# A change to a kernel

A Trainium2 kernel in raw Bass. Each change is traced through the code before it is run; then its result is given, and at the end why.

## The inputs

From the reference program:

~~~python
kernel_name = 'mk_vit_tower_cls_d2_tok_img1024_r4_7b53d7'
~~~

The reference program's inputs, by name, type and shape:

~~~text
x: float32 [16, 3, 96, 96]
cls_tok: float32 [1, 1, 256]
L0_tok_W: float32 [256, 768]
L0_tok_b: float32 [256]
L0_tok_cls_token: float32 [1, 1, 256]
L0_tok_pos_embedding: float32 [1, 37, 256]
L0_attn_x_r: float32 [256]
L0_attn_x_w: float32 [256]
L0_attn_x_k: float32 [256]
L0_attn_x_v: float32 [256]
L0_attn_x_a: float32 [256]
L0_attn_x_g: float32 [256]
L0_attn_k_k: float32 [256]
L0_attn_k_a: float32 [256]
L0_attn_r_k: float32 [16, 16]
L0_attn_W_r: float32 [256, 256]
L0_attn_W_k: float32 [256, 256]
L0_attn_W_v: float32 [256, 256]
L0_attn_W_o: float32 [256, 256]
L0_attn_w_lora_a: float32 [256, 64]
L0_attn_w_lora_b: float32 [64, 256]
L0_attn_w_lora_bias: float32 [256]
L0_attn_a_lora_a: float32 [256, 64]
L0_attn_a_lora_b: float32 [64, 256]
L0_attn_a_lora_bias: float32 [256]
L0_attn_g_lora_a: float32 [256, 128]
L0_attn_g_lora_b: float32 [128, 256]
L0_attn_g_lora_bias: float32 [256]
L0_attn_gn_weight: float32 [256]
L0_attn_gn_bias: float32 [256]
L0_ffn_ln1_g: float32 [256]
L0_ffn_ln1_b: float32 [256]
L0_ffn_w1: float32 [1024, 256]
L0_ffn_b1: float32 [1024]
L0_ffn_ln2_g: float32 [1024]
L0_ffn_ln2_b: float32 [1024]
L0_ffn_w2: float32 [256, 1024]
L0_ffn_b2: float32 [256]
L1_attn_Wq: float32 [256, 256]
L1_attn_Wk: float32 [256, 256]
L1_attn_Wv: float32 [256, 256]
L1_attn_Wo: float32 [256, 256]
L1_attn_bo: float32 [256]
L1_attn_adaptive_threshold: float32 []
L1_ffn_w_router: float32 [16, 256]
L1_ffn_gate_up_proj: float32 [16, 256, 1024]
L1_ffn_down_proj: float32 [16, 512, 256]
L1_ffn_w_gate: float32 [512, 256]
L1_ffn_w_up: float32 [512, 256]
L1_ffn_w_down: float32 [256, 512]
~~~

## The kernel

This version passes the check below. Parts that the changes do not touch are left out, as marked.

~~~python
from contextlib import ExitStack
import concourse.bass as bass
from concourse import mybir
P = 128
B = 16
T = 38
D = 256
NT = 5
NP = NT * P
NTOK = B * T
TPT = P // B
GT = 4
NH, HD = 16, 16
KD = D // P
KP = 768 // P
HID = 1024
KH = HID // P
NE, F = 16, 512
KF = F // P
KEEP = T // 2
C = 80
RING = 4
XTRA = -(-(NTOK // (C + 1)) // RING) * RING
TRASH = (NE + XTRA) * C
EPS = 1e-5
EXP_MINUS_HALF = 0.6065306597126334
NEG = -3.0e38
PA, PW, PB, PK, PV, PR = range(6)
NV = 6
HG = 8
CW = D // HG
ST = 2 * HD * HD
ROW = HG * NV * CW
F32 = mybir.dt.float32
I32 = mybir.dt.int32
ALU = mybir.AluOpType
ACT = mybir.ActivationFunctionType
X = mybir.AxisListType.X
MIX, LN1G, LN1B, B1, LN2G, LN2B, NPV = 0, 10, 12, 14, 22, 30, 38
C_E, C_VALID, C_TROW, C_K, C_HM, C_PADROW, NCST = 0, 16, 21, 26, 34, 42, 47
KK_, KA_, RK_, GNW, GNB = range(5)
class Link:
    def __init__(self, eng, sem):
        self.eng, self.sem, self.n = eng, sem, 0
    def __call__(self, ins):
        self.n += 1
        ins.then_inc(self.sem, 1)
        self.eng.wait_ge(self.sem, self.n)
def pipeline(eng, stages, count, unroll, peel):
    last = max(lag for _, lag in stages)
    assert peel % unroll == 0 and count % unroll == 0 and peel >= last
    for k in range(peel):
        for fn, lag in stages:
            if k >= lag:
                fn(k - lag, (k - lag) % unroll)
    with eng.Fori(peel // unroll, count // unroll) as i:
        for u in range(unroll):
            for fn, lag in stages:
                fn(i * unroll + (u - lag), (u - lag) % unroll)
    for k in range(count, count + last):
        for fn, lag in stages:
            if k - lag < count:
                fn(k - lag, (k - lag) % unroll)
def pipeline_rings(eng, stages, more):
    for k in range(RING):
        for fn, lag in stages:
            if k >= lag:
                fn(k - lag, k - lag)
    with eng.Fori(1, more + NE // RING) as i:
        for u in range(RING):
            for fn, lag in stages:
                fn(i * RING + (u - lag), (u - lag) % RING)
    for k in range(max(lag for _, lag in stages)):
        for fn, lag in stages:
            if k < lag:
                fn(more * RING + (NE + k - lag), (k - lag) % RING)
def scan_groups(j, group):
    for g in range(j * TPT // GT, min((j + 1) * TPT, T + GT - 1) // GT):
        group(g, min(GT, T - g * GT))
def build(nc, a, out):
    with ExitStack() as ctx:
        def sb(name, shape, dt=F32):
            return ctx.enter_context(nc.sbuf_tensor(name, shape, dt))
        def sem(name):
            return ctx.enter_context(nc.semaphore(name))
        def dram(name, shape):
            return nc.dram_tensor(name, shape, F32, kind="Internal").ap()
        psum = ctx.enter_context(nc.psum_tensor("psum", [P, 8 * 512], F32))
        def ps(bank, lo, hi, rows=P):
            return psum[0:rows, bank * 512 + lo:bank * 512 + hi]
        packed_dram = dram("packed_dram", [NP, ROW])
        o_dram = dram("o_dram", [NP, D])
        v_dram = dram("v_dram", [NP, D])
        xs_dram = dram("xs_dram", [TRASH + P, D])
        ys_dram = dram("ys_dram", [TRASH + P, D])
        ident, tri, ones = sb("ident", [P, P]), sb("tri", [P, P]), sb("ones", [P, P])
        neghalf = sb("neghalf", [P, NH])
        cst = sb("cst", [P, NCST])
# ... lines 99 to 123 left out
        r2 = sb("r2", [P, 10240])
        def carve(region, at, *shape):
            n = 1
            for s in shape:
                n *= s
            v = region[:, at:at + n]
            if len(shape) == 1:
                return v
            names = ["x", "y", "z", "w"][:len(shape)]
            return v.rearrange(f"p ({' '.join(names)}) -> p {' '.join(names)}",
                               **dict(zip(names, shape)))
# ... lines 135 to 153 left out
        hgT, sqT = carve(r2, 0, KH, NP), carve(r2, KH * NP, KH, NP)
        qT, kT = carve(r2, 0, KD, B * T), carve(r2, 1216, KD * B * T)
        qm = carve(r2, 2432, 2, 864)
        wk1, wk2 = carve(r2, 4160, 5, T), carve(r2, 4350, 5, T)
        ex, keep, pm = carve(r2, 4540, 2, 5, T), carve(r2, 4920, 2, 5, T), carve(r2, 5300, 2, 5, T)
# ... lines 159 to 202 left out
        LOADED = 16 * TPT
# ... lines 204 to 217 left out
        qm_zero, qm_ready, sc_mm, sc_ready, nb_ready, keep_ready, exp_ready, pm_ready, rinv_ready, pn_ready = [
            sem(n) for n in ("qm_zero", "qm_ready", "sc_mm", "sc_ready", "nb_ready", "keep_ready", "exp_ready",
                             "pm_ready", "rinv_ready", "pn_ready")]
# ... lines 221 to 237 left out
        SCAN_DVE, SCAN_POOL = 6, 3
        GROUPS = -(-T // GT)
        STEPS = [min(TPT, T - TPT * j) for j in range(NT)]
        sr_flat = sr[:].rearrange("p s u x -> p (s u x)")
        def tcol(t, v):
            return scan_in[:, bass.ds(t * (NV * CW) + v * CW, CW)].rearrange("p (h j) -> p h j", h=2)
        def along_i(v):
            return v.unsqueeze(2).broadcast_to([P, 2, HD, HD])
        def along_j(v):
            return v.unsqueeze(3).broadcast_to([P, 2, HD, HD])
        def s4(v):
            return v.rearrange("p (h i j) -> p h i j", h=2, i=HD)
        def wgu_src(e):
            return a["gate_up"][e].rearrange("(k p) n -> p k n", p=P)
        def wdn_src(e):
            return a["down"][e].rearrange("(k p) n -> p k n", p=P)
        block = ctx.enter_context(nc.Block())
        @block.sync
        def _(sp):
            def load_patches(j):
                lo, hi = max(2 * B, j * P), min(NTOK, (j + 1) * P)
                src = a["xT"][:, KP * (lo - 2 * B):KP * (hi - 2 * B)]
                sp.dma_start(xT[:, :, lo:hi], src.rearrange("p (k n) -> p k n", k=KP)).then_inc(l_x[j], 16)
            load_patches(0)
            sp.dma_start(tokw, a["tokw"].rearrange("p (k n) -> p k n", k=KP)).then_inc(l_emb, 16)
# ... lines 263 to 307 left out
            def fetch_o(j):
                steps = STEPS[j]
                sp.wait_ge(o_copied, -(-(j * TPT + steps) // GT) + 1)
                src = o_scan[:, j * TPT * CW:(j * TPT + steps) * CW].rearrange("p (t c) -> p t c", t=steps)
                sp.dma_start(o_dram[j * P:j * P + steps * B].rearrange("(t b) (h c) -> (b h) t c", b=B, h=HG), src)\
                  .then_inc(o_out, 16)
                sp.wait_ge(o_out, 16 * (j + 1))
                sp.wait_ge(xT_mm, j + 1)
                sp.dma_start(xn_tok[0:steps * B, j], o_dram[j * P:j * P + steps * B]).then_inc(o_loaded, 16)
            repack(0)
            for buf, first, end in ((xs_dram, 0, TRASH + P), (ys_dram, NE * C, TRASH + P)):
                for lo in range(first, end, P):
                    hi = min(lo + P, end)
                    sp.dma_start(buf[lo:hi], a["zero"][0:hi - lo]).then_inc(zero_out, 16)
            repack(1)
            repack(2)
# ... lines 324 to 331 left out
            def load_w(e, s):
                sp.dma_start(wgu[:, s], wgu_src(e)).then_inc(w_loaded[s], 16)
                sp.dma_start(wdn[:, s], wdn_src(e)).then_inc(w_loaded[s], 16)
# ... lines 335 to 341 left out
            def load_v(n, s):
                if not isinstance(n, int) or n >= 2:
                    sp.wait_ge(pv_mm, n - 1)
                sp.dma_start(vS[0:T, s], v_img[n]).then_inc(v_loaded[s], 16)
            pipeline(sp, [(load_v, 0)], B, 2, 2)
            sp.wait_ge(ctl_ready, 1)
            more = sp.value_load(ctl[0:1, NE + XTRA:NE + XTRA + 1], min_val=0, max_val=XTRA // RING)
            for j in range(NT):
                sp.wait_ge(xs_out[j], 16)
            def load_x(e, s):
                if not isinstance(e, int) or e >= RING:
                    sp.wait_ge(ex_mm, e - RING + 1)
                sp.dma_start(xsS[0:C, s], xs_dram[bass.ds(e * C, C)]).then_inc(x_loaded[s], 16)
            def load_next(e, s):
                if not isinstance(e, int) or e >= RING:
                    expert = sp.value_load(ctl[0:1, bass.ds(e, 1)], min_val=0, max_val=NE - 1)
                    sp.wait_ge(y_mm, e - RING + 1)
                    load_w(expert, s)
            def store_y(e, s):
                sp.wait_ge(ys_ready, e + 1)
                sp.dma_start(ys_dram[bass.ds(e * C, C)], ysS[0:C, s % 2]).then_inc(ys_out[s % 2], 16)
            pipeline_rings(sp, [(load_x, 0), (load_next, 0), (store_y, 3)], more)
            for j in range(NT):
                sp.wait_ge(res_ready, j + 1)
                n = min(P, NTOK - j * P)
                sp.dma_start(out[j * P:j * P + n], xn_tok[0:n, j]).then_inc(stored, 16)
            sp.wait_ge(stored, 16 * NT)
        @block.tensor
        def _(pe):
            mm = nc.tensor.matmul
            def layer(dst, lhs, rhs, chunks, inc=None):
                for k in range(chunks):
                    ins = mm(dst, lhs(k), rhs(k), start=(k == 0), stop=(k == chunks - 1))
                return ins
            def turn(s, j):
                pe.wait_ge(xn_ready, NT * s + j + 1)
                if NT * s + j >= 2:
                    pe.wait_ge(xT_ready, NT * s + j - 1)
                for k in range(KD):
                    ins = nc.tensor.transpose(ps(j % 2, 256 + k * P, 256 + (k + 1) * P),
                                              xn_tok[:, j, k * P:(k + 1) * P], ident[:])
                ins.then_inc(xT_mm, 1)
            pe.wait_ge(consts_set, 2)
            def abs_row_of(i, bank, k0, kn):
                pe.wait_ge(abs_sum, i + 1)
                for k in range(kn):
                    ins = mm(ps(bank, k * P, (k + 1) * P, 1), absum[:, k0 + k:k0 + k + 1], ident[:],
                             start=True, stop=True)
                ins.then_inc(abs_row, 1)
            def abs_to_all(i, bank):
                pe.wait_ge(abs_one, i + 1)
                mm(ps(bank, 0, 1), ones[0:1, :], tern[0:1, 3 * i:3 * i + 1], start=True, stop=True)\
                    .then_inc(abs_all, 1)
            pe.wait_ge(l_emb, 16 * 6)
            for j in range(NT):
                pe.wait_ge(l_x[j], 16)
                if j >= 2:
                    pe.wait_ge(h_ready, j - 1)
                dst = ps(j % 2, 0, D)
                for k in range(KP):
                    mm(dst, xT[:, k, j * P:(j + 1) * P], tokw[:, k], start=(k == 0), stop=False)
                mm(dst, selT[0:40, j * P:(j + 1) * P], table[0:40], start=False, stop=True).then_inc(emb_mm, 1)
            pe.wait_ge(l_cst, 32)
            pe.wait_ge(h_ready, NT)
            for j in range(NT):
                turn(0, j)
            def project(j):
                if j == 0:
                    pe.wait_ge(l_rw, 16 * 7)
                pe.wait_ge(mix_ready, j + 1)
                if j >= 2:
                    pe.wait_ge(k_packed, j - 1)
                    pe.wait_ge(rv_packed, j - 1)
                    pe.wait_ge(lora_ready, j - 1)
                m = mix[:, j % 2]
                layer(ps(2 + j % 2, 0, D), lambda k: m[:, 0, k], lambda k: w4[:, 0, k], KD)
                layer(ps(2 + j % 2, D, 2 * D), lambda k: m[:, 2, k], lambda k: w4[:, 1, k], KD)
                layer(ps(4 + j % 2, 0, D), lambda k: m[:, 3, k], lambda k: w4[:, 2, k], KD)
                layer(ps(4 + j % 2, D, D + P, 64), lambda k: lora_a[:, k, 0:64], lambda k: m[:, 1, k], KD)
                layer(ps(4 + j % 2, D + P, D + 2 * P, 64), lambda k: lora_a[:, k, 64:128], lambda k: m[:, 4, k], KD)\
                    .then_inc(proj_mm, 1)
            def lora_out(j):
                pe.wait_ge(lora_ready, j + 1)
                if j >= 2:
                    pe.wait_ge(a_ready, j - 1)
                ins = mm(ps(6 + j % 2, 0, D), lwT[0:65, j % 2], wlb[:], start=True, stop=True)
                if j < 2:
                    ins.then_inc(o_mm, 1)
                mm(ps(6 + j % 2, D, 2 * D), laT[0:65, j % 2], alb[:], start=True, stop=True).then_inc(z_mm, 1)
            def scan_out(j):
                def group(g, steps):
                    pe.wait_ge(scan_dve, g * (GT * SCAN_DVE) + (steps * SCAN_DVE + 2))
                    pe.wait_ge(o_copied, g + 1)
                    src = sr_flat[:, bass.ds((g - j * TPT // GT) * (GT * ST), steps * ST)]
                    src = src.rearrange("p (x j) -> p j x", j=HD)
                    for jj in range(HD):
                        ins = mm(ps(0, 0, steps * CW), ident[:], src[:, jj], start=(jj == 0), stop=(jj == HD - 1))
                    ins.then_inc(o_mm, 1)
                scan_groups(j, group)
            def gate_turn():
                for j in range(NT):
                    pe.wait_ge(rv_packed, j + 1)
                    pe.wait_ge(a_ready, NT)
                    pe.wait_ge(w_packed, NT)
                    if j >= 2:
                        pe.wait_ge(rT_ready, j - 1)
                    for k in range(KD):
                        ins = nc.tensor.transpose(ps(6 + j % 2, k * P, (k + 1) * P),
                                                  g_tok[:, j, k * P:(k + 1) * P], ident[:])
                    ins.then_inc(rT_mm, 1)
            def gate_hidden():
                pe.wait_ge(rT_ready, NT)
                pe.wait_ge(lora_ready, NT)
                for lo, hi in ((0, 512), (512, NP)):
                    ins = layer(psum[:, 4 * 512 + lo:4 * 512 + hi], lambda k: lora_a[:, k, P:2 * P],
                                lambda k: rT[:, k, lo:hi], KD)
                ins.then_inc(ga_mm, 1)
            def gate():
                pe.wait_ge(sg_ready, 1)
                pe.wait_ge(l_mid, 48)
                for j in range(NT):
                    if j >= 2:
                        pe.wait_ge(g_ready, j - 1)
                    mm(ps(6 + j % 2, 0, D), sgT[:, j * P:(j + 1) * P], glb[:], start=True, stop=False)
                    mm(ps(6 + j % 2, 0, D), ones[0:1, :], brow[0:1, 0], start=False, stop=True).then_inc(g_mm, 1)
            project(0)
            lora_out(0)
            project(1)
            lora_out(1)
            project(2)
            lora_out(2)
            scan_out(0)
            project(3)
            lora_out(3)
            scan_out(1)
            project(4)
            lora_out(4)
            scan_out(2)
            gate_turn()
            scan_out(3)
            gate_hidden()
            scan_out(4)
            pe.wait_ge(k_packed, NT)
            abs_row_of(0, 2, 0, KD)
            abs_to_all(0, 2)
            gate()
            for j in range(NT):
                pe.wait_ge(y_ready, j + 1)
                if j >= 2:
                    pe.wait_ge(yT_ready, j - 1)
                for k in range(KD):
                    ins = nc.tensor.transpose(ps(1 + j % 2, 256 + k * P, 256 + (k + 1) * P),
                                              xn_tok[:, j, k * P:(k + 1) * P], ident[:])
                ins.then_inc(yT_mm, 1)
                pe.wait_ge(yT_ready, j + 1)
                if j >= 2:
                    pe.wait_ge(h_ready, NT + j - 1)
                layer(ps(3 + j % 2, 0, D), lambda k: xnT[:, k, B + j * P:B + (j + 1) * P],
                      lambda k: w4[:, 3, k], KD).then_inc(wo_mm, 1)
            for j in range(NT):
                turn(1, j)
            pe.wait_ge(xT_ready, 2 * NT)
            pe.wait_ge(h_ready, 2 * NT)
            pe.wait_ge(tern_ready, 1)
            for m in range(KH):
                if m == 1:
                    pe.wait_ge(g_ready, NT)
                    abs_row_of(1, 6, KD, KH)
                if m == 2:
                    abs_to_all(1, 6)
                if m == 5:
                    pe.wait_ge(tern_ready, 2)
                    for c, col in ((0, LN2G), (1, LN2B)):
                        ins = layer(ps(6 + c, 0, D, 1), lambda k: pvec[:, col + k:col + k + 1],
                                    lambda k: w2t[:, k], KH)
                    ins.then_inc(rows2_mm, 1)
                if m == 6:
                    pe.wait_ge(rows2_set, 1)
                    for c in range(2):
                        ins = mm(ps(6, c * D, (c + 1) * D), ones[0:1, :], row2[0:1, c], start=True, stop=True)
                    ins.then_inc(bc2_mm, 1)
                if m >= 3:
                    pe.wait_ge(f1_ready, m - 2)
                base = 2 * (m % 3) * 512
                for lo, hi in ((0, 512), (512, NP)):
                    ins = layer(psum[:, base + lo:base + hi], lambda k: w1t[:, k, m * P:(m + 1) * P],
                                lambda k: xnT[:, k, B + lo:B + hi], KD)
                ins.then_inc(f1_mm, 1)
            pe.wait_ge(f1_ready, KH)
            pe.wait_ge(bc2_set, 1)
            pe.wait_ge(sqsum_ready, 1)
            for j in range(NT):
                if j >= 2:
                    pe.wait_ge(h_ready, 2 * NT + j - 1)
                layer(ps(6 + j % 2, 0, D + 1), lambda k: hgT[:, k, j * P:(j + 1) * P], lambda k: w2g[:, k], KH)
                mm(ps(6 + j % 2, 300, 301), sqT[:, 0, j * P:(j + 1) * P], ones[:, 0:1], start=True, stop=True)\
                    .then_inc(f2_mm, 1)
            for j in range(NT):
                turn(2, j)
            pe.wait_ge(xT_ready, 3 * NT)
            pe.wait_ge(h_ready, 3 * NT)
            for w in range(2):
                for m in range(KD):
                    base = 2 * (1 + w * KD + m if w * KD + m < 3 else 1) * 512
                    if w * KD + m == 3:
                        pe.wait_ge(q_ready, 1)
                    for lo, hi in ((0, 512), (512, NP)):
                        ins = layer(psum[:, base + lo:base + hi], lambda k: wat[:, w, k, m * P:(m + 1) * P],
                                    lambda k: xnT[:, k, B + lo:B + hi], KD)
                    ins.then_inc(q_mm, 1)
            for j in range(NT):
                if j >= 2:
                    pe.wait_ge(v_ready, j - 1)
                layer(ps(j % 2, 0, D), lambda k: xnT[:, k, B + j * P:B + (j + 1) * P],
                      lambda k: wat[:, 2, k], KD).then_inc(v_mm, 1)
            pe.wait_ge(q_ready, 4)
            pe.wait_ge(v_ready, NT)
            def plain(dst):
                mm(dst, ones[0:1, 0:64], ones[0:1, 0:1], start=True, stop=True)
            def scores(n, s):
                pe.wait_ge(qm_ready, n + 1)
                if not isinstance(n, int) or n >= 2:
                    pe.wait_ge(sc_ready, n - 1)
                for tile, parts in enumerate((
                        ((0, 0, 64),), ((128, 0, P),), ((256, 0, P), (384, 1, 64)), ((512, 1, P),), ((640, 1, P),))):
                    for i, (at, half, hi) in enumerate(parts):
                        ins = mm(ps(s, tile * T, (tile + 1) * T), qm[0:hi, s, at:at + P],
                                 kT[0:hi, bass.ds(n * T + half * (B * T), T)],
                                 start=(i == 0), stop=(i == len(parts) - 1))
                ins.then_inc(sc_mm, 1)
            def turn_probs(n, s):
                pe.wait_ge(pn_ready, n + 1)
                if not isinstance(n, int) or n >= 2:
                    pe.wait_ge(pt_ready, n - 1)
                plain(ps(2 + 2 * s, 0, 1, 64))
                for tile in range(5):
                    ins = nc.tensor.transpose(ps(2 + 2 * s, tile * P, (tile + 1) * P, T), pm[:, s, tile], ident[:])
                ins.then_inc(pt_mm, 1)
            def values(n, s):
                pe.wait_ge(pt_ready, n + 1)
                pe.wait_ge(v_loaded[s], (n - s) * 8 + 16)
                if not isinstance(n, int) or n >= 2:
                    pe.wait_ge(ot_ready, n - 1)
                plain(ps(6 + s, 0, 1, 64))
                for hh in range(NH):
                    ins = mm(ps(6 + s, hh * HD, (hh + 1) * HD, T), ptS[0:T, s, hh * T:(hh + 1) * T],
                             vS[0:T, s, hh * HD:(hh + 1) * HD], start=True, stop=True)
                ins.then_inc(pv_mm, 1)
            def turn_out(n, s):
                pe.wait_ge(pv_ready, n + 1)
                plain(ps(6 + s, 256, 257, 64))
                for k in range(KD):
                    ins = nc.tensor.transpose(ps(6 + s, 256 + k * T, 256 + (k + 1) * T),
                                              oS[0:T, s, k * P:(k + 1) * P], ident[0:T, 0:T])
                ins.then_inc(ot_mm, 1)
            pipeline(pe, [(scores, 0), (turn_probs, 2), (values, 3), (turn_out, 4)], B, 2, 4)
            pe.wait_ge(ot_ready, B)
            for j in range(NT):
                if j >= 2:
                    pe.wait_ge(h_ready, 3 * NT + j - 1)
                dst = ps(2 + j % 2, 0, D)
                for k in range(KD):
                    mm(dst, xnT[:, k, B + j * P:B + (j + 1) * P], wat[:, 3, k], start=(k == 0), stop=False)
                mm(dst, ones[0:1, :], brow[0:1, 2], start=False, stop=True).then_inc(ao_mm, 1)
            pe.wait_ge(l_late, 16 * 5)
            for j in range(NT):
                turn(3, j)
                pe.wait_ge(xT_ready, 3 * NT + j + 1)
                layer(ps(7, j * NE, (j + 1) * NE), lambda k: xnT[:, k, B + j * P:B + (j + 1) * P],
                      lambda k: wrt[:, k], KD).then_inc(lg_mm, 1)
            for f in range(KF):
                if f == 1:
                    pe.wait_ge(oh_ready, 1)
                    for j in range(NT):
                        dst = ps(3, j * NE, (j + 1) * NE)
                        for i in range(j):
                            mm(dst, ones[:], oh[:, i], start=(i == 0), stop=False)
                        mm(dst, tri[:], oh[:, j], start=(j == 0), stop=True)
                    layer(ps(3, NT * NE, (NT + 1) * NE), lambda k: ones[:], lambda k: oh[:, k], NT).then_inc(cnt_mm, 1)
                for u in range(2):
                    n = 2 * f + u
                    bnk = (4, 6)[u]
                    if n == 1:
                        pe.wait_ge(score_in, 1)
                    if f >= 1:
                        pe.wait_ge(sh_ready, f)
                    for lo, hi in ((0, 512), (512, NP)):
                        ins = layer(psum[:, bnk * 512 + lo:bnk * 512 + hi],
                                    lambda k: wsh[:, k, u * F + f * P:u * F + (f + 1) * P],
                                    lambda k: xnT[:, k, B + lo:B + hi], KD)
                    ins.then_inc(sh_mm, 1)
            pe.wait_ge(sh_ready, KF)
            def item_T(s, bnk=0):
                for k in range(KD):
                    ins = nc.tensor.transpose(ps(bnk, k * C, (k + 1) * C), xsS[0:C, s, k * P:(k + 1) * P],
                                              ident[0:C, 0:C])
                return ins
            def item_gu(s, u):
                for f in range(2 * KF):
                    ins = layer(ps(2 + 2 * u + f // KF, (f % KF) * C, (f % KF + 1) * C),
                                lambda k: wgu[:, s, k, f * P:(f + 1) * P], lambda k: xsT[:, s, k], KD)
                return ins
            def item_y(s, u):
                return layer(ps(6 + u, 0, D, C), lambda k: actE[:, u, k * C:(k + 1) * C],
                             lambda k: wdn[:, s, k], KF)
            def expert_T(e, s):
                pe.wait_ge(x_loaded[s], (e - s) * (16 // RING) + 16 if not isinstance(e, int) else 16 * (e // RING) + 16)
                if not isinstance(e, int) or e >= 2:
                    pe.wait_ge(ex_ready, e - 1)
                item_T(s, s % 2).then_inc(ex_mm, 1)
            def expert_gu(e, s):
                pe.wait_ge(ex_ready, e + 1)
                pe.wait_ge(w_loaded[s], (e - s) * (32 // RING) + 32 if not isinstance(e, int) else 32 * (e // RING) + 32)
                if not isinstance(e, int) or e >= 2:
                    pe.wait_ge(act_ready, e - 1)
                item_gu(s, s % 2).then_inc(gu_mm, 1)
            def expert_y(e, s):
                pe.wait_ge(act_ready, e + 1)
                if not isinstance(e, int) or e >= 2:
                    pe.wait_ge(ys_ready, e - 1)
                item_y(s, s % 2).then_inc(y_mm, 1)
            pe.wait_ge(ctl_ready, 1)
            more = pe.value_load(ctl[0:1, NE + XTRA:NE + XTRA + 1], min_val=0, max_val=XTRA // RING)
            pipeline_rings(pe, [(expert_T, 0), (expert_gu, 1), (expert_y, 2)], more)
            for j in range(NT):
                if j >= 2:
                    pe.wait_ge(ysum_ready, j - 1)
                layer(ps(4 + j % 2, 0, D), lambda k: shT[:, k, j * P:(j + 1) * P], lambda k: wsd[:, k], KF)\
                    .then_inc(sd_mm, 1)
        @block.scalar
        def _(act):
            fn = nc.scalar.activation
            step = Link(act, act_step)
            for j in range(NT):
                act.wait_ge(emb_mm, j + 1)
                fn(h_tok[:, j], ps(j % 2, 0, D), ACT.Copy).then_inc(h_ready, 1)
            def turned(s, j):
                act.wait_ge(xT_mm, NT * s + j + 1)
                src = ps(j % 2, 256, 512).rearrange("p (k n) -> p k n", k=KD)
                dst = xnT[:, :, B + j * P:B + (j + 1) * P]
                if s == 1:
                    fn(dst[:, 0], src[:, 0], ACT.Identity, scale=pvec[:, LN1G:LN1G + 1], bias=pvec[:, LN1B:LN1B + 1])
                    fn(dst[:, 1], src[:, 1], ACT.Identity, scale=pvec[:, LN1G + 1:LN1G + 2],
                       bias=pvec[:, LN1B + 1:LN1B + 2]).then_inc(xT_ready, 1)
                else:
                    fn(dst, src, ACT.Copy).then_inc(xT_ready, 1)
            for j in range(NT):
                turned(0, j)
            def lora(j):
                act.wait_ge(proj_mm, j + 1)
                if j >= 2:
                    act.wait_ge(z_mm, j - 1)
                step(fn(lwT[0:64, j % 2], ps(4 + j % 2, D, D + P, 64), ACT.Sigmoid, scale=2.0))
                ins = fn(laT[0:64, j % 2], ps(4 + j % 2, D + P, D + 2 * P, 64), ACT.Copy)
                if j == 0:
                    ins.then_inc(o_copied, 1)
                fn(lwT[0:64, j % 2], lwT[0:64, j % 2], ACT.Copy, scale=2.0, bias=-1.0).then_inc(lora_ready, 1)
                fn(g_tok[:, j], ps(2 + j % 2, 0, D), ACT.Copy)
                fn(pack[:, j, :, PR], ps(2 + j % 2, 0, D).rearrange("p (h c) -> p h c", h=HG), ACT.Copy)
                fn(pack[:, j, :, PV], ps(4 + j % 2, 0, D).rearrange("p (h c) -> p h c", h=HG), ACT.Copy)\
                    .then_inc(rv_packed, 1)
            def gates(j):
                act.wait_ge(z_mm, j + 1)
                if j >= 2:
                    act.wait_ge(k_packed, j - 1)
                if j >= 1:
                    act.wait_ge(w_packed, j)
                fn(a_tok[:, j % 2], ps(6 + j % 2, D, 2 * D), ACT.Sigmoid).then_inc(a_ready, 1)
                step(fn(w_tok, ps(6 + j % 2, 0, D), ACT.Sigmoid))
                fn(pack[:, j, :, PW], w_tok.rearrange("p (h c) -> p h c", h=HG), ACT.Copy, scale=EXP_MINUS_HALF)\
                    .then_inc(w_packed, 1)
            def square_k(j):
                act.wait_ge(kk_ready, j + 1)
                if j >= 1:
                    act.wait_ge(ss_ready, j)
                fn(sqk, kk, ACT.Square).then_inc(sq_ready, 1)
            def scan_copy(j, between=None):
                def group(g, steps):
                    act.wait_ge(o_mm, g + 3)
                    fn(o_scan[:, bass.ds(g * (GT * CW), steps * CW)], ps(0, 0, steps * CW), ACT.Copy)\
                        .then_inc(o_copied, 1)
                last = (j + 1) * TPT // GT - 1
                def copy(g, steps):
                    if between is not None and g == last:
                        square_k(between)
                    group(g, steps)
                scan_groups(j, copy)
            def gate_turned():
                for j in range(NT):
                    act.wait_ge(rT_mm, j + 1)
                    fn(rT[:, :, j * P:(j + 1) * P], ps(6 + j % 2, 0, 256).rearrange("p (k n) -> p k n", k=KD),
                       ACT.Copy).then_inc(rT_ready, 1)
            def gate_sigmoid():
                act.wait_ge(ga_mm, 1)
                fn(sgT, psum[:, 4 * 512:4 * 512 + NP], ACT.Sigmoid).then_inc(sg_ready, 1)
            def gate():
                for j in range(NT):
                    act.wait_ge(g_mm, j + 1)
                    fn(g_tok[:, j], ps(6 + j % 2, 0, D), ACT.Copy).then_inc(g_ready, 1)
            act.wait_ge(consts_set, 2)
            lora(0)
            gates(0)
            square_k(0)
            lora(1)
            gates(1)
            square_k(1)
            lora(2)
            gates(2)
            scan_copy(0, 2)
            lora(3)
            gates(3)
            scan_copy(1, 3)
            lora(4)
            gates(4)
            scan_copy(2, 4)
            gate_turned()
            scan_copy(3)
            gate_sigmoid()
            scan_copy(4)
            gate()
            for j in range(NT):
                act.wait_ge(cen_ready, j + 1)
                fn(gsq[:, j], xn_tok[:, j], ACT.Square).then_inc(gsq_ready, 1)
            act.wait_ge(gva_ready, NT)
            fn(grs[:], gva[:], ACT.Sqrt).then_inc(grs_ready, 1)
            for j in range(NT):
                act.wait_ge(yT_mm, j + 1)
                fn(xnT[:, :, B + j * P:B + (j + 1) * P],
                   ps(1 + j % 2, 256, 512).rearrange("p (k n) -> p k n", k=KD), ACT.Copy).then_inc(yT_ready, 1)
            for j in range(NT):
                turned(1, j)
            for m in range(KH):
                act.wait_ge(f1_mm, m + 1)
                base = 2 * (m % 3) * 512
                step(fn(hgT[:, m], psum[:, base:base + NP], ACT.Gelu, scale=tern[:, 1:2], bias=pvec[:, B1 + m:B1 + m + 1]))
                fn(sqT[:, m], hgT[:, m], ACT.Square).then_inc(f1_ready, 1)
            act.wait_ge(bc2_mm, 1)
            fn(bc2[:].rearrange("p r n -> p (r n)"), ps(6, 0, 2 * D), ACT.Copy).then_inc(bc2_set, 1)
            for j in range(NT):
                turned(2, j)
            for w in range(2):
                for m in range(KD):
                    base = 2 * (1 + w * KD + m if w * KD + m < 3 else 1) * 512
                    dst = qT[:, m] if w == 0 else kT[:, m * B * T:(m + 1) * B * T]
                    act.wait_ge(q_mm, w * KD + m + 1)
                    fn(dst.rearrange("p (b t) -> p b t", b=B),
                       psum[:, base:base + NTOK].rearrange("p (t b) -> p b t", b=B), ACT.Copy).then_inc(q_ready, 1)
            for j in range(NT):
                act.wait_ge(v_mm, j + 1)
                fn(g_tok[:, j], ps(j % 2, 0, D), ACT.Copy).then_inc(v_ready, 1)
            def copy_scores(n, s):
                act.wait_ge(sc_mm, n + 1)
                if not isinstance(n, int) or n >= 2:
                    act.wait_ge(keep_ready, n - 1)
                    act.wait_ge(exp_ready, n - 1)
                fn(scS[:, s].rearrange("p i k -> p (i k)"), ps(s, 0, 5 * T), ACT.Copy).then_inc(sc_ready, 1)
            def exps(n, s):
                act.wait_ge(nb_ready, n + 1)
                if not isinstance(n, int) or n >= 2:
                    act.wait_ge(pm_ready, n - 1)
                for tile in range(5):
                    ins = fn(ex[:, s, tile], scS[:, s, tile], ACT.Exp, scale=0.25,
                             bias=nb[:, s, tile:tile + 1])
                ins.then_inc(exp_ready, 1)
            def copy_probs(n, s):
                act.wait_ge(pt_mm, n + 1)
                if not isinstance(n, int) or n >= 2:
                    act.wait_ge(pv_mm, n - 1)
                fn(ptS[0:T, s, 0:NTOK], psum[0:T, (2 + 2 * s) * 512:(2 + 2 * s) * 512 + NTOK], ACT.Copy)\
                    .then_inc(pt_ready, 1)
            def copy_o(n, s):
                act.wait_ge(pv_mm, n + 1)
                if not isinstance(n, int) or n >= 2:
                    act.wait_ge(ot_mm, n - 1)
                fn(oS[0:T, s], ps(6 + s, 0, D, T), ACT.Copy).then_inc(pv_ready, 1)
            def copy_oT(n, s):
                act.wait_ge(ot_mm, n + 1)
                for k in range(KD):
                    flat = xnT[:].rearrange("p k n -> p (k n)")
                    dst = flat[:, bass.DynSlice(n + (B + k * (B + NP)), T, step=B)]
                    ins = fn(dst, ps(6 + s, 256 + k * T, 256 + (k + 1) * T), ACT.Copy)
                ins.then_inc(ot_ready, 1)
            pipeline(act, [(copy_scores, 0), (exps, 0), (copy_probs, 2), (copy_o, 3), (copy_oT, 4)], B, 2, 4)
            for j in range(NT):
                turned(3, j)
# ... lines 827 to 840 left out
            def item_xT(s, bnk=0):
                return fn(xsT[:, s], ps(bnk, 0, KD * C).rearrange("p (k n) -> p k n", k=KD), ACT.Copy)
            def expert_xT(e, s):
                act.wait_ge(ex_mm, e + 1)
                if not isinstance(e, int) or e >= RING:
                    act.wait_ge(gu_mm, e - RING + 1)
                item_xT(s, s % 2).then_inc(ex_ready, 1)
            def expert_silu(e, s):
                act.wait_ge(gu_mm, e + 1)
                if not isinstance(e, int) or e >= 2:
                    act.wait_ge(act_ready, e - 1)
                fn(sgE[:, s % 2], ps(2 + 2 * (s % 2), 0, KF * C), ACT.Silu).then_inc(silu_ready, 1)
            def expert_copy(e, s):
                act.wait_ge(y_mm, e + 1)
                if isinstance(e, int):
                    if e >= 2:
                        act.wait_ge(ys_out[s % 2], 16 * (e // 2))
                else:
                    act.wait_ge(ys_out[s % 2], (e - s % 2) * 8)
                fn(ysS[0:C, s % 2], ps(6 + s % 2, 0, D, C), ACT.Copy).then_inc(ys_ready, 1)
# ... lines 861 to 864 left out
        def _(dve):
            v = nc.vector
            step = Link(dve, dve_step)
            v.memset(ones[:], 1.0).then_inc(consts_set, 1)
            v.memset(xnT[:, :, 0:B], 0.0)
            v.memset(neghalf[:], -0.5)
# ... lines 871 to 874 left out
            def ternary(i, wt, k0, kn, bank):
                w, below, c = wt[:].rearrange("p k n -> p (k n)"), sr_flat[:, 0:HID * KD], 3 * i
                v.tensor_reduce(absum[:, k0:k0 + kn], wt[:], X, ALU.add, apply_absolute_value=True)\
                    .then_inc(abs_sum, 1)
                dve.wait_ge(abs_row, i + 1)
# ... lines 880 to 888 left out
            def ln_stats(s, j):
                dve.wait_ge(h_ready, NT * s + j + 1)
                step(v.bn_stats(stat[:, j], h_tok[:, j]))
                step(v.bn_aggr(mv[:, j], stat[:, j]))
                if s == 1:
                    v.tensor_scalar(ve[:, j:j + 1], mv[:, j, 1:2], 1.0 + EPS, EPS * EPS, ALU.mult, ALU.add)\
                        .then_inc(ve_ready, 1)
                else:
                    v.tensor_scalar(ve[:, j:j + 1], mv[:, j, 1:2], EPS, None, ALU.add).then_inc(ve_ready, 1)
            def ln_apply(s, j):
                dve.wait_ge(rstd_ready, NT * s + j + 1)
                v.tensor_scalar(xn_tok[:, j], h_tok[:, j], mv[:, j, 0:1], rstd[:, j:j + 1], ALU.subtract, ALU.mult)\
                    .then_inc(xn_ready, 1)
            def layernorm(s, before=None):
                for j in range(NT + 1):
                    if j < NT:
                        if before:
                            before(j)
                        ln_stats(s, j)
                    if j >= 1:
                        ln_apply(s, j - 1)
# ... lines 910 to 924 left out
            def hc(x):
                return x.rearrange("p (h c) -> p h c", h=HG)
            def hoc(x):
                return x.rearrange("p (h o c) -> p h o c", h=HG, o=2)
            def keys(j):
                psk = ps(2 + j % 2, D, 2 * D)
                dve.wait_ge(rv_packed, j + 1)
                v.tensor_tensor(kk, psk, rows[:, KK_], ALU.mult).then_inc(kk_ready, 1)
                dve.wait_ge(a_ready, j + 1)
                step(v.scalar_tensor_tensor(am, a_tok[:, j % 2], -1.0, rows[:, KA_], ALU.add, ALU.mult))
                v.scalar_tensor_tensor(pack[:, j, :, PK], hc(am), 1.0, hc(psk), ALU.add, ALU.mult)
            def keys_sum(j):
                dve.wait_ge(sq_ready, j + 1)
                step(v.tensor_reduce(ss[:], sqk.rearrange("p (h d) -> p h d", h=NH), X, ALU.add))
                v.tensor_scalar(ss[:], ss[:], 1e-24, None, ALU.max).then_inc(ss_ready, 1)
            def keys_norm(j):
                dve.wait_ge(rn_ready, j + 1)
                step(v.tensor_scalar(rn[:], rn[:], -1.0, None, ALU.mult))
                dst = pack[:, j, :, PA]
                step(v.tensor_tensor(dst.rearrange("p h (o c) -> p h o c", o=2), hoc(kk),
                                     rn[:].rearrange("p (h o) -> p h o", h=HG).unsqueeze(3).broadcast_to([P, HG, 2, HD]),
                                     ALU.mult))
                v.scalar_tensor_tensor(pack[:, j, :, PB], dst, -1.0, hc(a_tok[:, j % 2]), ALU.mult, ALU.mult)\
                    .then_inc(k_packed, 1)
            def scan(j):
# ... lines 950 to 952 left out
                def times_r(g, u):
                    dst = sr_flat[:, bass.ds((g - j * TPT // GT) * (GT * ST) + u * ST, ST)]
                    v.tensor_tensor(s4(dst), s4(state), along_i(tcol(g * GT + u, PR)), ALU.mult).then_inc(scan_dve, 1)
                def group(g, steps):
                    for u in range(steps):
                        t, at, now, lead = g * GT + u, g * (GT * SCAN_DVE), u * SCAN_DVE + 2, int(u == 0)
                        dve.wait_ge(scan_dve, at + (now - 1))
                        v.tensor_tensor(s4(prod), s4(state), along_i(tcol(t, PA)), ALU.mult).then_inc(scan_dve, 1)
                        v.tensor_tensor(kv[:, 0:256].rearrange("p (i j) -> p i j", i=HD),
                                        tcol(t, PV)[:, 0].unsqueeze(2).broadcast_to([P, HD, HD]),
                                        tcol(t, PK)[:, 0].unsqueeze(1).broadcast_to([P, HD, HD]), ALU.mult)\
                            .then_inc(scan_dve, 1)
                        dve.wait_ge(scan_dve, at + (now + lead))
                        v.tensor_reduce(sa[:], prod.rearrange("p (x j) -> p x j", j=HD), X, ALU.add)\
                            .then_inc(scan_dve, 1)
                        if u >= 1:
                            if u == 1:
                                dve.wait_ge(o_mm, g + 1)
                            times_r(g, u - 1)
                        dve.wait_ge(scan_dve, at + (now + 2 + lead))
                        v.tensor_tensor(s4(outer), along_j(sa[:].rearrange("p (h i) -> p h i", h=2)),
                                        along_i(tcol(t, PB)), ALU.mult).then_inc(scan_dve, 1)
                        dve.wait_ge(scan_dve, at + (now + 4))
                        dve.wait_ge(scan_pool, g * (GT * SCAN_POOL) + ((u + 1) * SCAN_POOL + 1))
                        v.tensor_tensor(state, outer, carried, ALU.add).then_inc(scan_dve, 1)
# ... lines 978 to 1015 left out
            def heads(x):
                return x.rearrange("p (h d) -> p h d", h=NH)
            def spread(x):
                return x.unsqueeze(2).broadcast_to([P, NH, HD])
# ... lines 1020 to 1038 left out
            def add_to_h(src):
                def add(j):
                    src_ap, s, n = src(j)
                    dve.wait_ge(s, n)
                    v.tensor_tensor(h_tok[:, j], h_tok[:, j], src_ap, ALU.add).then_inc(h_ready, 1)
                return add
# ... lines 1045 to 1061 left out
            def ffn_stats(j):
                dve.wait_ge(f2_mm, j + 1)
                b = 6 + j % 2
                v.tensor_scalar(fst[:, j, 0:1], ps(b, D, D + 1), -1.0 / HID, None, ALU.mult)
                step(v.tensor_scalar(fst[:, j, 1:2], ps(b, 300, 301), 1.0 / HID, EPS, ALU.mult, ALU.add))
                step(v.tensor_tensor(fst[:, j, 2:3], fst[:, j, 0:1], fst[:, j, 0:1], ALU.mult))
                v.tensor_tensor(fst[:, j, 3:4], fst[:, j, 1:2], fst[:, j, 2:3], ALU.subtract).then_inc(fv_ready, 1)
                step(v.scalar_tensor_tensor(xn_tok[:, j], bc2[:, 0], fst[:, j, 0:1], ps(b, 0, D), ALU.mult, ALU.add))
            def ffn_apply(j):
                dve.wait_ge(frs_ready, j + 1)
                step(v.tensor_tensor(fst[:, j, 5:6], fst[:, j, 4:5], tern[:, 4:5], ALU.mult))
                step(v.scalar_tensor_tensor(xn_tok[:, j], xn_tok[:, j], fst[:, j, 5:6], bc2[:, 1], ALU.mult, ALU.add))
                v.tensor_tensor(h_tok[:, j], h_tok[:, j], xn_tok[:, j], ALU.add).then_inc(h_ready, 1)
# ... lines 1075 to 1081 left out
            dve.wait_ge(f2_mm, NT)
            v.memset(qm, 0.0).then_inc(qm_zero, 1)
            step(v.tensor_scalar(thr[:], thr[:], 0.0, 1.0, ALU.max, ALU.min))
            step(v.tensor_scalar(thr[:], thr[:], 4.0, None, ALU.mult))
            step(v.tensor_scalar(thr5[:], cst[:, C_PADROW:C_PADROW + 5], thr[:], None, ALU.add))
            def plain():
                v.memset(cell[:, 0:1], 0.0)
            def first(n, k):
                return isinstance(n, int) and n < k
            def keep_mask(n, s):
                v.tensor_tensor(keep[:, s], scS[:, s], cthr[:, s].unsqueeze(2).broadcast_to([P, 5, T]), ALU.is_ge)\
                    .then_inc(keep_ready, 1)
            def sum_probs(n, s):
                dve.wait_ge(pm_ready, n + 1)
                v.tensor_reduce(rinv[:, s], pm[:, s], X, ALU.add).then_inc(sum_ready, 1)
            def invert_sums(n, s):
                dve.wait_ge(sum_ready, n + 1)
                v.reciprocal(rinv[:, s], rinv[:, s]).then_inc(rinv_ready, 1)
            def topk(n, s):
# ... lines 1101 to 1103 left out
                if first(n, 1):
                    plain()
                else:
                    done(0)
# ... lines 1108 to 1116 left out
                done(2)
                plain() if first(n, 1) else sum_probs(n - 1, 1 - s)
                for i in range(5):
                    ins = v.max(mx[:, s, i, 8:16], wk1[:, i])
                ins.then_inc(top_step, 1)
                done(3)
                plain() if first(n, 1) else invert_sums(n - 1, 1 - s)
                for i in range(5):
                    ins = v.match_replace(wk2[:, i], mx[:, s, i, 8:16], wk1[:, i], NEG)
                ins.then_inc(top_step, 1)
                done(4)
                plain()
                for i in range(5):
                    ins = v.max(mx[:, s, i, 16:24], wk2[:, i])
                ins.then_inc(top_step, 1)
                done(5)
                v.tensor_tensor(cthr[:, s], mx[:, s, :, KEEP - 1], thr5[:], ALU.max).then_inc(top_step, 1)
            pipeline(dve, [(topk, 0)], B, 2, 2)
            dve.wait_ge(top_step, 6 * B)
            keep_mask(B - 1, 1)
# ... lines 1137 to 1139 left out
            def wide(x, n=NE):
                return x.unsqueeze(2).broadcast_to([P, NT, n])
# ... lines 1142 to 1151 left out
            def shared_act(f):
                dve.wait_ge(sh_silu, f + 1)
                dve.wait_ge(sh_mm, 2 * f + 2)
                v.tensor_tensor(shT[:, f], gshT, psum[:, 6 * 512:6 * 512 + NP], ALU.mult).then_inc(sh_ready, 1)
# ... lines 1156 to 1162 left out
            for m in range(2, XTRA + 1):
                step(v.scalar_tensor_tensor(ex16[:, 0], cnt, float(C * m), ex16[:, 0], ALU.is_gt, ALU.add))
            step(v.tensor_tensor_scan(ex16[:, 1], ones[:, 0:NE], ex16[:, 0], 0.0, ALU.mult, ALU.add))
            step(v.tensor_tensor(ex16[:, 2], ex16[:, 1], ex16[:, 0], ALU.subtract))
            step(v.tensor_tensor(rt1[:], oh[:], ex16[:, 2].unsqueeze(1).broadcast_to([P, NT, NE]), ALU.mult))
# ... lines 1168 to 1189 left out
            def expert_act(e, s):
                dve.wait_ge(silu_ready, e + 1)
                if not isinstance(e, int) or e >= 2:
                    dve.wait_ge(y_mm, e - 1)
                v.tensor_tensor(actE[:, s % 2], sgE[:, s % 2], ps(3 + 2 * (s % 2), 0, KF * C), ALU.mult)\
                    .then_inc(act_ready, 1)
# ... lines 1196 to 1206 left out
        def _(pool):
# ... lines 1208 to 1210 left out
            def ln_pow(s, j):
                pool.wait_ge(ve_ready, NT * s + j + 1)
                g.tensor_tensor(rstd[:, j:j + 1], ve[:, j:j + 1], neghalf[:, 0:1], ALU.pow).then_inc(rstd_ready, 1)
            for j in range(NT):
                ln_pow(0, j)
            def key_pow(j):
                pool.wait_ge(ss_ready, j + 1)
                g.tensor_tensor(rn[:], ss[:], neghalf[:], ALU.pow).then_inc(rn_ready, 1)
            def rk(j):
                pool.wait_ge(k_packed, j + 1)
                pool.wait_ge(rv_packed, j + 1)
                dst = bonus[:, j].rearrange("p (h c) -> p h c", h=HG)
                g.tensor_tensor(dst, pack[:, j, :, PR], pack[:, j, :, PK], ALU.mult).then_inc(pool_step, 1)
                pool.wait_ge(pool_step, j + 1)
                g.tensor_tensor(bonus[:, j], bonus[:, j], rows[:, RK_], ALU.mult).then_inc(rk_ready, 1)
            def scan(j):
                pool.wait_ge(scan_loaded, LOADED + 16 * j)
                pool.wait_ge(scan_dve, 2)
                def group(g, steps):
                    for u in range(steps):
                        t, lead = g * GT + u, int(u == 0)
                        done = g * (GT * SCAN_POOL) + (u * SCAN_POOL + 1)
                        at, now = g * (GT * SCAN_DVE), u * SCAN_DVE + 2
                        pool.wait_ge(scan_pool, done)
                        nc.gpsimd.tensor_tensor(kv[:, 256:512].rearrange("p (i j) -> p i j", i=HD),
                                         tcol(t, PV)[:, 1].unsqueeze(2).broadcast_to([P, HD, HD]),
                                         tcol(t, PK)[:, 1].unsqueeze(1).broadcast_to([P, HD, HD]), ALU.mult)\
                            .then_inc(scan_pool, 1)
                        pool.wait_ge(scan_dve, at + (now - 1))
                        nc.gpsimd.tensor_tensor(s4(decayed), s4(state), along_i(tcol(t, PW)), ALU.mult)\
                            .then_inc(scan_pool, 1)
                        pool.wait_ge(scan_pool, done + 2)
                        pool.wait_ge(scan_dve, at + (now + 1 + lead))
                        nc.gpsimd.tensor_tensor(carried, decayed, kv, ALU.add).then_inc(scan_pool, 1)
                scan_groups(j, group)
# ... lines 1246 to 1279 left out
            def mask_q(n, s):
                if not isinstance(n, int) or n >= 2:
                    pool.wait_ge(sc_mm, n - 1)
                src = qT[:, :, bass.ds(n * T, T)].unsqueeze(2).broadcast_to([P, KD, HG, T])
                dst = qm[:, s].rearrange("p (k n) -> p k n", k=KD)[:, :, 0:HG * T]
                g.tensor_tensor(dst.rearrange("p k (h q) -> p k h q", h=HG), src, mask, ALU.mult)\
                    .then_inc(qm_ready, 1)
            def mask_p(n, s):
                pool.wait_ge(exp_ready, n + 1)
                pool.wait_ge(keep_ready, n + 1)
                if not isinstance(n, int) or n >= 2:
                    pool.wait_ge(pt_mm, n - 1)
                g.tensor_tensor(pm[:, s], ex[:, s], keep[:, s], ALU.mult).then_inc(pm_ready, 1)
            def norm_p(n, s):
                pool.wait_ge(rinv_ready, n + 1)
                g.tensor_tensor(pm[:, s], pm[:, s], rinv[:, s].unsqueeze(2).broadcast_to([P, 5, T]), ALU.mult)\
                    .then_inc(pn_ready, 1)
            def probs(n, s):
                mask_p(n, s)
                if not isinstance(n, int) or n + 2 < B:
                    mask_q(n + 2, s)
                norm_p(n, s)
            mask_q(0, 0)
            mask_q(1, 1)
            pipeline(pool, [(probs, 0)], B - 2, 2, 2)
            probs(B - 2, 0)
            probs(B - 1, 1)
# ... lines 1307 to 1312 left out
            for j in range(NT):
                g.indirect_dma_start(xs_dram, bass.IndirectOffsetOnAxis(slot[:, j:j + 1], 0), xs_tok[:, j], None)\
                    .then_inc(xs_out[j], 16)
            pool.wait_ge(ctl_ready, 1)
            more = pool.value_load(ctl[0:1, NE + XTRA:NE + XTRA + 1], min_val=0, max_val=XTRA // RING)
            for half in range(2):
                pool.wait_ge(ys_out[half], more * (8 * RING) + 8 * NE)
            g.tensor_tensor(cell[:, 1:2], neghalf[:, 0:1], neghalf[:, 0:1], ALU.add)
            for j in range(NT):
                g.indirect_dma_start(ygat[:, j], None, ys_dram, bass.IndirectOffsetOnAxis(slot[:, j:j + 1], 0))\
                    .then_inc(yg_loaded[j], 16)
def kernel(x, cls_tok, **w):
# ... lines 1325 to 1328 left out
    def chunks(m):
        k, n = m.shape
        return m.reshape(k // P, P, n).transpose(1, 0, 2).reshape(P, -1)
    def cols(v):
        return v.reshape(-1, P).T
# ... lines 1334 to 1352 left out
    arrays = {
# ... lines 1354 to 1361 left out
        "ident": np.eye(P, dtype=np.float32),
        "tri": np.triu(np.ones((P, P), np.float32), 1),
        "cst": cst,
        "zero": np.zeros((P, D), np.float32),
# ... lines 1366 to 1385 left out
    args = {n[3:]: nc.dram_tensor(n, m.shape, mb.dt.from_np(m.dtype), kind="ExternalInput").ap()
            for n, m in arrays.items()}
    out = nc.dram_tensor("out", [NTOK, D], F32, kind="ExternalOutput").ap()
# ... lines 1389 to 1392 left out
~~~

## The check

Each version is built for the chip and then run in the instruction-level simulator with its race detector on. The run must end, and the outputs must be finite and agree with the reference within bounds. A version can fail by a data race, a semaphore race, a deadlock, NaN or inf, wrong values, a read of memory that it has not written, or a refusal by the build. The simulator fills memory that was never written with NaN and refuses most reads of bytes that still belong to an earlier tile. The race detector takes semaphore waits and drains, with what follows from them, as order. Queue order serves between TensorE's matmuls and transposes, except in the row-tile case below; on another engine it does not order a compute instruction's write after an earlier compute instruction's read, whatever the distance. It also counts as data races, when nothing orders them, two engines on one PSUM bank and 32-partition quadrant, reads included; two matmuls from different row tiles of one tiling mode into one bank and quadrant; and two Pool instructions in which different Q7 cores both read or both write the same 16 partitions, the cores being counted from each operand's start partition. A wait on an engine's compute instruction covers its earlier compute instructions. Most reads of SBUF or PSUM bytes last written under another tensor's name are refused, padding included.

## Change 1, to the kernel above

~~~diff
--- before.py
+++ after.py
@@ -556,8 +556,6 @@
                       lambda k: wat[:, 2, k], KD).then_inc(v_mm, 1)
             pe.wait_ge(q_ready, 4)
             pe.wait_ge(v_ready, NT)
-            def plain(dst):
-                mm(dst, ones[0:1, 0:64], ones[0:1, 0:1], start=True, stop=True)
             def scores(n, s):
                 pe.wait_ge(qm_ready, n + 1)
                 if not isinstance(n, int) or n >= 2:
@@ -566,14 +564,13 @@
                         ((0, 0, 64),), ((128, 0, P),), ((256, 0, P), (384, 1, 64)), ((512, 1, P),), ((640, 1, P),))):
                     for i, (at, half, hi) in enumerate(parts):
                         ins = mm(ps(s, tile * T, (tile + 1) * T), qm[0:hi, s, at:at + P],
-                                 kT[0:hi, bass.ds(n * T + half * (B * T), T)],
+                                 kT[0:hi, half * B * T + n * T:half * B * T + (n + 1) * T],
                                  start=(i == 0), stop=(i == len(parts) - 1))
                 ins.then_inc(sc_mm, 1)
             def turn_probs(n, s):
                 pe.wait_ge(pn_ready, n + 1)
                 if not isinstance(n, int) or n >= 2:
                     pe.wait_ge(pt_ready, n - 1)
-                plain(ps(2 + 2 * s, 0, 1, 64))
                 for tile in range(5):
                     ins = nc.tensor.transpose(ps(2 + 2 * s, tile * P, (tile + 1) * P, T), pm[:, s, tile], ident[:])
                 ins.then_inc(pt_mm, 1)
@@ -582,19 +579,20 @@
                 pe.wait_ge(v_loaded[s], (n - s) * 8 + 16)
                 if not isinstance(n, int) or n >= 2:
                     pe.wait_ge(ot_ready, n - 1)
-                plain(ps(6 + s, 0, 1, 64))
                 for hh in range(NH):
                     ins = mm(ps(6 + s, hh * HD, (hh + 1) * HD, T), ptS[0:T, s, hh * T:(hh + 1) * T],
                              vS[0:T, s, hh * HD:(hh + 1) * HD], start=True, stop=True)
                 ins.then_inc(pv_mm, 1)
             def turn_out(n, s):
                 pe.wait_ge(pv_ready, n + 1)
-                plain(ps(6 + s, 256, 257, 64))
                 for k in range(KD):
                     ins = nc.tensor.transpose(ps(6 + s, 256 + k * T, 256 + (k + 1) * T),
                                               oS[0:T, s, k * P:(k + 1) * P], ident[0:T, 0:T])
                 ins.then_inc(ot_mm, 1)
-            pipeline(pe, [(scores, 0), (turn_probs, 2), (values, 3), (turn_out, 4)], B, 2, 4)
+            for k in range(B + 4):
+                for fn, lag in ((scores, 0), (turn_probs, 2), (values, 3), (turn_out, 4)):
+                    if 0 <= k - lag < B:
+                        fn(k - lag, (k - lag) % 2)
             pe.wait_ge(ot_ready, B)
             for j in range(NT):
                 if j >= 2:
~~~

### Trace

1. Hunks in order.
   - Removal of `def plain(dst)` in the TensorE block.
   - `scores`: the kT slice changes from `bass.ds(n * T + half * (B * T), T)` to a Python slice.
   - `turn_probs`: the matmul into bank 2+2s, column 0, rows 0..63 goes.
   - `values`: the matmul into bank 6+s, column 0 goes.
   - `turn_out`: the matmul into bank 6+s, column 256 goes.
   - `pipeline(pe, ...)` becomes a Python loop over `range(B + 4)`. The waits, `then_inc` lines and other operands stay.

2. Does any caller of the removed name remain? The TensorE block is printed whole. Its three calls were in `turn_probs`, `values` and `turn_out`, and all are removed. `def plain():` in the vector block is another function in another scope. No undefined name results.

3. Does the plain loop give the same stage order? The old call had unroll 2, peel 4, count 16.
   - Peel k=0..3: k=0 scores(0,0); k=1 scores(1,1); k=2 scores(2,0), turn_probs(0,0); k=3 scores(3,1), turn_probs(1,1), values(0,0).
   - `Fori(2, 8)`: i=2, u=0 gives scores(4,0), turn_probs(2,0), values(1,1), turn_out(0,0). New k=4 gives the same with `(k - lag) % 2`: 0, 0, 1, 0.
   - A middle trip, k=9: scores(9,1), turn_probs(7,1), values(6,0), turn_out(5,1). The old i=4, u=1 agrees.
   - Tail k=16..19: k=16 has turn_probs(14,0), values(13,1), turn_out(12,0); k=19 has only turn_out(15,1). `0 <= k - lag < B` admits these alone.
   Each stage runs 16 times, so ot_mm, pt_mm, pv_mm and sc_mm each end at 16.

4. Are the waits right with n always an int? The wait `v_loaded[s] >= (n - s) * 8 + 16` gives 16 for n=0 and n=1, 32 for n=2, and (15-1)*8+16=128 for n=15. The eighth load on slot 1 raises it to 128. Waits such as `sc_ready, n - 1` are skipped for n<2, as the old peel did, and start at 1 for n=2. At n=15 they ask for 14, which copy_scores(13) supplies. The cross-engine order of waits is unaltered, so the other engines' loops meet the same increments. No new cycle appears.

5. Is the kT slice in bounds and the same bytes? kT has KD*B*T = 1216 columns. half=0, n=0: 0..38. half=1, n=7: 608+266=874..912. half=1, n=15: 608+570=1178..1216, the exact end. The old start n*38+half*608 matches, and T columns are taken. n is never a loop register now, so a Python slice works.

6. Did the removed matmuls supply bytes that are read?
   - Bank 2+2s: they wrote column 0 of rows 0..63. The transposes write rows 0..37 over 640 columns, and `copy_probs` reads rows 0:T, columns 0..607, all covered.
   - Bank 6+s: 16 heads write columns 0..255 of rows 0..37; `copy_o` reads `ps(6 + s, 0, D, T)`, the same.
   - Column 256: `turn_out` writes [128, 38] twice, columns 256..331, and `copy_oT` reads precisely those.
   Nothing reads the removed ones.

7. Did they clear written-bits that matter? The head matmuls have `start=True`, and each overwrites its own columns, which the Trainium skill's PSUM page says happens after clearing the bank's bits. No group stays open across heads, so cleared neighbours keep their data. The fp32 transposes have the same call form as `turn`, which has no preceding matmul and yields correct data. A group in `scores` that accumulates (tile 2) closes within its own two adjacent matmuls. This part is covered.

8. Does a row-tile or bank collision appear? All operands start at partition 0: qm[0:64] or [0:128], ptS[0:38], oS[0:38], pm full. No second row tile exists, so queue order serves. Against ScalarE in bank 6+s: values(2) waits ot_ready 1, after copy_oT(0); turn_out(0) waits pv_ready 1, after copy_o(0). For bank 2+2s, turn_probs(2) waits pt_ready 1. These waits stood before the removed matmul and now stand before the first transpose or head matmul, so no cover was lost.

9. Do the loop variables `k`, `fn`, `lag` disturb later closures? `turn_out`, `item_T` and `layer` bind their own k, and the lambdas take k as a parameter. `fn` is not otherwise used in this block. There is no effect.

10. Weighing: the riskiest change is the first transpose into banks 2+2s and 6+s without the earlier matmul. It is closed by `pt_ready, n - 1`, `ot_ready, n - 1` and `pv_ready, n + 1`, with every column read being written anew. No fault is found in the order, counts, bounds or bytes, so the forecast is that it passes.

Verdict before the run: it passes the check (chance of passing: 95 in 100).

### Result

The version passed the check.

## Why change 1 passed

A near version failed with a data race:

~~~text
PsumBankConflict: PSUM bank conflict (core 0): PE WRITE(psum) and the earlier PE WRITE(psum) both use PSUM bank 0, partitions 0-31, and nothing orders them: the earlier instruction is PE instruction #463 and engine PE is only synchronized with PE instructions through #462. PSUM collision: two Tensor Engine matmuls from different row tiles (stationary operands at SBUF partitions 0 and 64, tiling mode 64x128) write the same PSUM bank quadrant (partitions 0-127 and 0-127) without ordering. The PE array runs different row tiles of one tiling mode concurrently; on trn2 this is NRT error 1004 (PSUM_COLLISION) at 4 or more fp32 columns per matmul and silently wrong sums at 1-2 columns.
[cut]
~~~

From that version to this one:

~~~diff
--- before.py
+++ after.py
@@ -562,9 +562,8 @@
                     pe.wait_ge(sc_ready, n - 1)
                 for tile, parts in enumerate((
-                        ((0, 0, 0, 64),), ((128, 0, 0, P),), ((256, 0, 64, P), (384, 1, 0, 64)),
-                        ((512, 1, 0, P),), ((640, 1, 64, P),))):
-                    for i, (at, half, lo, hi) in enumerate(parts):
-                        ins = mm(ps(s, tile * T, (tile + 1) * T), qm[lo:hi, s, at:at + P],
-                                 kT[lo:hi, half * B * T + n * T:half * B * T + (n + 1) * T],
+                        ((0, 0, 64),), ((128, 0, P),), ((256, 0, P), (384, 1, 64)), ((512, 1, P),), ((640, 1, P),))):
+                    for i, (at, half, hi) in enumerate(parts):
+                        ins = mm(ps(s, tile * T, (tile + 1) * T), qm[0:hi, s, at:at + P],
+                                 kT[0:hi, half * B * T + n * T:half * B * T + (n + 1) * T],
                                  start=(i == 0), stop=(i == len(parts) - 1))
                 ins.then_inc(sc_mm, 1)
~~~

The easiest place to break is `scores`, in bank s, where one score tile sums two matmuls: `(256, 0, P), (384, 1, 64)`. Both operands are cut as `qm[0:hi, ...]` and `kT[0:hi, ...]`, so every stationary operand of the stage starts at partition 0. With no second row tile, TensorE queue order serves between these writes.

The near version narrowed the rows with `lo`, giving parts such as `(256, 0, 64, P), (384, 1, 0, 64)`: two 64-row matmuls at partitions 64 and 0 into the same columns of one bank. Its message reports stationary operands at partitions 0 and 64, tiling mode 64x128, bank 0, unordered. The likely pair is tile 0's `(0, 0, 0, 64)`, the first matmul after those known complete, and `(256, 0, 64, P)`; the message names no tile. The deciding rule is in the message, and the Trainium skill's PSUM page agrees that different row tiles may not write one bank at once.

The new loop keeps every stage's index, slot and wait, and `copy_probs`, `copy_o` and `copy_oT` read only columns that transposes or head matmuls write. The removed matmuls fed no reader.

The trace in hindsight. The forecast was right. Step 8 decided it: it listed the start partitions of the operands and concluded that no second row tile exists, which is exactly what the near version's message turns on. Steps 3 and 4 recount correctly: k=9 gives scores 9, turn_probs 7, values 6, turn_out 5, and `v_loaded[1]` reaches 128 for n=15. The slice end of 1216 in step 5 and the 640 transposed columns in step 6 also hold. The pass settles, for the simulator, the doubts of steps 6 and 7 about removing the small matmuls. Their effect on a chip was not run.

To carry over. When the contraction rows of matmuls sharing a PSUM bank are re-cut, or their loop is rewritten, list each stationary operand's start partition and row count: on different row tiles of one tiling mode, queue order does not separate the writes.
